# A change to a kernel

A Trainium2 kernel in raw Bass. Each change is traced through the code before it is run; then its result is given, and at the end why.

## The inputs

The reference program's inputs, by name, type and shape:

~~~text
x: float32 [4, 512, 256]
ctx_1024: float32 [4, 64, 256]
mask_Bx1xS2_ik0: int32 [4, 1, 64]
g_xattn: float32 [1]
g_ffn: float32 [1]
L0_xattn_WQ: float32 [256, 256]
L0_xattn_bQ: float32 [256]
L0_xattn_WK: float32 [256, 256]
L0_xattn_bK: float32 [256]
L0_xattn_WV: float32 [256, 256]
L0_xattn_bV: float32 [256]
L0_xattn_WO: float32 [256, 256]
L0_xattn_bO: float32 [256]
L0_ffn_w_gate: float32 [256, 8]
L0_ffn_b_gate: float32 [8]
L0_ffn_W1: float32 [8, 256, 1024]
L0_ffn_b1: float32 [8, 1024]
L0_ffn_W2: float32 [8, 1024, 256]
L0_ffn_b2: float32 [8, 256]
~~~

## The kernel

This version passes the check below. Parts that the changes do not touch are left out, as marked.

~~~python
from contextlib import ExitStack
import numpy as np
import concourse.bass as bass
from concourse import mybir
F32 = mybir.dt.float32
F16 = mybir.dt.float16
BF16 = mybir.dt.bfloat16
I32 = mybir.dt.int32
ALU = mybir.AluOpType
ACT = mybir.ActivationFunctionType
AX = mybir.AxisListType
P = 128
B, S, D = 4, 512, 256
KEYS = 64
HEADS, DK = 16, 16
DC = D // P
N = B * S
TILES = N // P
TPB = S // P
PAIRS = HEADS // 2
PVW = 2 * DK + 2
E, F = 8, 1024
FC = F // P
HALF = F // 2
SLOTS = TILES + E - 1
NONE = N
EPS = 1e-5
SPLIT_AT = 4
POOL_CUTS = 4
PSC = 4096.0
WSC = 16.0
CHUNKS = 2 * E
PLACE = 4 * F
MAGIC = 12582912.0
QUAD = 32
BCH = (F + D) // 2
BROWS = 2 * QUAD + E
C_ID = 0
C_BLK = C_ID + P
C_EM8 = C_BLK + P // DK
C_K128 = C_EM8 + E
C_VAL = C_K128 + TILES
C_ECOL = C_VAL + TILES
C_SLOT = C_ECOL + 1
C_END = C_SLOT + SLOTS
H_UP = 0
H_ONE = H_UP + P
H_IOTA = H_ONE + P
H_END = H_IOTA + P
def flamingo_block(nc, x, ctx, mask_row, mask_col, gates, wq, wk, wv, wo, bias_cols, bias_rows,
                   w_gate, b_gate, w1, w2, b12, c32, c16, out):
    x1_dram = nc.dram_tensor("x1_rows", (N, D), F32, kind="Internal").ap()
    with ExitStack() as stack:
        def sb(name, shape, dt=F32):
            return stack.enter_context(nc.sbuf_tensor(name, shape, dt))
        def sem(name):
            return stack.enter_context(nc.semaphore(name))
        weights = [sb("weights_even", [P, (E + 1) * PLACE], F16), sb("weights_odd", [P, E * PLACE], F16)]
        def w_part(t, odd, n):
            half_places = weights[odd][:, :].rearrange("p (t f) -> p t f", f=PLACE // 2)
            return half_places[:, t - odd + n // 2, n % 2 * F:(n % 2 + 1) * F]
        def w_raw(t, odd, layer):
            half_places = weights[1 - odd][:, :].bitcast(F32).rearrange("p (t f) -> p t f", f=F)
            return half_places[:, t + odd + layer, :]
# ... lines 65 to 72 left out
        c32_sb = sb("c32_sb", [P, C_END])
        c16_sb = sb("c16_sb", [P, H_END], F16)
        ident = c32_sb[:, C_ID:C_ID + P]
        bg_sb = sb("bg_sb", [P, E])
# ... lines 77 to 83 left out
        work_a = sb("work_a", [P, F])
        work_b = sb("work_b", [P, F])
        work_c = sb("work_c", [P, F])
        shifted, probs, probs_t = work_a, work_b, work_c
        h_hi = work_a[:, :].bitcast(F16).rearrange("p (n f) -> p n f", n=2)
        h_lo = work_c[:, :].bitcast(F16).rearrange("p (n f) -> p n f", n=2)
        ctx_sb = work_a[:, 0:2 * D].rearrange("p (r d) -> p r d", r=2)
        ctx_t = work_a[:, 2 * D:4 * D].rearrange("p (c r) -> p c r", c=DC)
        ctx_t2 = work_b[:, :].rearrange("p (c b i k) -> p c b i k", c=DC, b=B, i=2)
        wk_sb = work_c[:, 0:2 * D].rearrange("p (c d) -> p c d", c=DC)
        wv_sb = work_c[:, 2 * D:4 * D].rearrange("p (c d) -> p c d", c=DC)
# ... lines 95 to 108 left out
        xc = sb("xc", [P, D])
        xt_pair = sb("xt_pair", [P, 2, DC, P])
        q_t = sb("q_t", [P, DC, P])
        masked = xc[:, :].rearrange("p (b k) -> p b k", b=B)
# ... lines 113 to 117 left out
        stats = sb("stats", [P, 6])
        mean_var = sb("mean_var", [P, TILES, 2])
        rstd = sb("rstd", [P, TILES])
        x1_now = sb("x1_now", [P, D])
        small = sb("small", [P, 5])
        mv = small[:, 0:2]
        var2 = sb("var2", [P, TILES])
        tail = stage[:, SLOTS * D + SLOTS * P // 2:]
        r_a, r_b, cmp_k = (tail[:, n * P:(n + 1) * P].rearrange("p (t e) -> p t e", e=E) for n in range(3))
        cmp_k = cmp_k.rearrange("p t e -> p (t e)").rearrange("p (e t) -> p e t", e=E)
        cmp_s = tail[:, 3 * P:3 * P + SLOTS * E].rearrange("p (a e) -> p a e", e=E)
        pick_a = tail[:, 3 * P + SLOTS * E:].bitcast(F16)[:, 0:TILES * SLOTS].rearrange(
            "p (t a) -> p t a", t=TILES)
        r_t = sb("r_t", [P, TILES])
        r_u = sb("r_u", [P, TILES])
        prob = sb("prob", [P, TILES])
        onehot = sb("onehot", [P, TILES + 1, E], F16)
        n_tiles = sb("n_tiles", [P, E])
        ends = sb("ends", [P, E])
        base = sb("base", [P, E])
        slot_e = sb("slot_e", [P, SLOTS])
        slot_is = sb("slot_is", [BROWS, SLOTS])
        slot_ei = sb("slot_ei", [P, SLOTS], I32)
        pos = sb("pos", [P, TILES])
        slot_a = sb("slot_a", [P, TILES])
        slot_b = sb("slot_b", [P, TILES])
        pick_b = work_b[:, :].bitcast(F16).rearrange("p (t n) -> p t n", t=TILES)
        picked = early[:, :].bitcast(F16)[:, 0:TILES * 4 * SLOTS].rearrange(
            "p (t n a) -> p t n a", t=TILES, n=4)
        xt3 = work_b[:, :].bitcast(F16)[:, 0:4 * D].rearrange("p (n s c t) -> p n s c t", n=2, s=2, c=DC)
        p_parts = sb("p_parts", [P, 3, TILES], F16)
        table = sb("table", [P, 3, SLOTS])
        idx_out = sb("idx_out", [P, SLOTS], I32)
        idx_in = sb("idx_in", [P, SLOTS], I32)
        gate_p = sb("gate_p", [P, SLOTS])
        b12_f = sb("b12_f", [BROWS, BCH])
        b12_part = sb("b12_part", [BROWS, BCH], BF16)
        b12_rows = sb("b12_rows", [BROWS, F + D], BF16)
        select = stage[0:BROWS, SLOTS * D:].bitcast(BF16)[:, 0:SLOTS * P].rearrange(
            "p (a t) -> p a t", t=P)
        std3, rstd3, unused = (small[:, n:n + 1] for n in (2, 3, 4))
        ps = stack.enter_context(nc.psum_tensor("ps", [P, 8 * 512], F32))
        def bank(n, count=1):
            return ps[:, 512 * n:512 * (n + count)]
        ps_scores = bank(0, 2)
        ps_pt = bank(2, 2)
        ps_x = bank(4)
        ps_out = bank(5)
        ps_pv = bank(6)
        ps_q = bank(7)
        LOGIT = PAIRS * PVW
        ps_logits = ps_pv[:, LOGIT:LOGIT + TILES * E].rearrange("p (t e) -> p t e", e=E)
        ps_rank = ps_q[:, 0:(TILES + 1) * E].rearrange("p (t e) -> p t e", e=E)
        ps_table = ps_out[:, 0:4 * SLOTS]
        ps_h = [bank(0, 2), bank(2, 2)]
        ps_y = bank(5)
        ctx_loaded = sem("ctx_loaded")
        mrow_loaded = sem("mrow_loaded")
        mcol_loaded = sem("mcol_loaded")
# ... lines 177 to 235 left out
        xc_ready = sem("xc_ready")
        var_kept = sem("var_kept")
        x1_stored = sem("x1_stored")
        logits_made = sem("logits_made")
        route = sem("route")
        var2_ready = sem("var2_ready")
        std2_ready = sem("std2_ready")
        lshift_ready = sem("lshift_ready")
# ... lines 244 to 248 left out
        idx_made = sem("idx_made")
        idx_ready = sem("idx_ready")
        ppicks_ready = sem("ppicks_ready")
        ptable_made = sem("ptable_made")
        gate_p_ready = sem("gate_p_ready")
        gathered = sem("gathered")
# ... lines 255 to 260 left out
        turned3 = sem("turned3")
        xt_hi_ready = sem("xt_hi_ready")
# ... lines 263 to 271 left out
        def tile(t):
            return not isinstance(t, int) or 0 <= t < TILES
        def pipeline1(eng, step, before=None):
            for i in range(-2, FULL1[0]):
                if before:
                    before(i)
                step(i, i % 2)
            if before:
                before(FULL1[0])
            with eng.Fori(FULL1[0], FULL1[1] - 1, 2) as i:
                for n in range(2):
                    step(i + n, n)
            for i in range(FULL1[1], TILES + 2):
                if before:
                    before(i)
                step(i, i % 2)
        FULL3 = (1, 1 + (SLOTS - 4) // 2 * 2)
        def slot(a):
            return not isinstance(a, int) or 0 <= a < SLOTS
        def pipeline3(eng, step, before=None):
            for a in range(-3, FULL3[0]):
                if before:
                    before(a)
                step(a, a % 2)
            with eng.Fori(FULL3[0], FULL3[1] - 1, 2) as a:
                for n in range(2):
                    step(a + n, (FULL3[0] + n) % 2)
            for a in range(FULL3[1], SLOTS):
                step(a, a % 2)
        def wait_past(eng, s, value):
            if not isinstance(value, int) or value > 0:
                eng.wait_ge(s, value)
        def spread_keys(eng, b):
            for c in range(DC):
                ins = eng.tensor_tensor(
                    k_blk[:, b, c, :].rearrange("p (h k) -> p h k", k=KEYS),
                    k_m[:, c, b, :].unsqueeze(1).to_broadcast([P, P // DK, KEYS]),
                    c32_sb[:, C_BLK:C_BLK + P // DK].unsqueeze(2).to_broadcast([P, P // DK, KEYS]),
                    ALU.mult)
            return ins
        @block.sync
        def _(sp):
            def load_x(n):
                sp.dma_start(x_sb[:, n * TPB:(n + 1) * TPB, :],
                             x[n * S:(n + 1) * S, :].rearrange("(t p) d -> p t d", p=P)
                             ).then_inc(x_loaded[n], 16)
            def load_biases(n):
                for q in range(3):
                    sp.dma_start(b12_f[q * QUAD:q * QUAD + E, :], b12[:, n * BCH:(n + 1) * BCH]
                                 ).then_inc(b12_loaded, 16)
# ... lines 322 to 337 left out
            def load_weights(t, odd):
                sp.dma_start(w_raw(t, odd, 0), w1[bass.ds(t * P, P), :]).then_inc(w1_loaded, 16)
                sp.dma_start(w_raw(t, odd, 1).rearrange("p (f d) -> p f d", d=D),
                             w2[bass.ds(t * HALF, HALF), :].rearrange("(f p) d -> p f d", p=P)
                             ).then_inc(w2_loaded, 16)
            def last_weights_loaded(t):
                sp.wait_ge(w1_loaded, 16 * t)
                sp.wait_ge(w2_loaded, 16 * t)
            def store_rows(t):
                sp.wait_ge(x1_made, t + 1)
                sp.dma_start(x1_dram[bass.ds(t * P, P), :], x1_now[:, :]).then_inc(x1_stored, 16)
# ... lines 349 to 370 left out
        def _(pool):
            pool.dma_start(mcol_i[:, :], mask_col).then_inc(mcol_loaded, 16)
            pool.dma_start(gates_sb[:, :], gates.partition_broadcast(P)).then_inc(gates_loaded, 16)
            def split_biases(n, k):
                cols = slice(n * BCH, (n + 1) * BCH)
                if k == 0:
                    pool.wait_ge(b12_loaded, 48 * (n + 1))
                    if (n + 1) * BCH == F + D:
                        pool.tensor_scalar(b12_f[:, F - n * BCH:], b12_f[:, F - n * BCH:], WSC, None,
                                           ALU.mult).then_inc(b2_scaled, 1)
                        pool.wait_ge(b2_scaled, 1)
                    ins = pool.tensor_copy(b12_rows[:, cols], b12_f[:, :])
# ... lines 383 to 404 left out
            def add_bias(t):
                pool.wait_ge(xn_ready, t + 1)
                pool.tensor_tensor(x_sb[:, t, :], x_sb[:, t, :], bo_g[:, :], ALU.add
                                   ).then_inc(xb_ready, 1)
            def split_low(t, odd):
                pool.wait_ge(w1_hi_made, t + 1)
                for q in range(POOL_CUTS):
                    cols = slice(q * F // POOL_CUTS, (q + 1) * F // POOL_CUTS)
                    ins = pool.tensor_tensor(w_part(t, odd, 1)[:, cols], w_raw(t, odd, 0)[:, cols],
                                             w_part(t, odd, 0)[:, cols], ALU.subtract)
                ins.then_inc(w1_lo_made, 1)
# ... lines 416 to 435 left out
            last_row = pool.to_reg(N - 1)
            pool.wait_ge(idx_ready, 2)
            pool.wait_ge(x1_stored, 16 * TILES)
            def gather(g):
                wait_past(pool, gathered, 16 * g)
                pool.indirect_dma_start(residual[:, g, :], None, x1_dram,
                                        bass.IndirectOffsetOnAxis(ap=idx_in[:, g:g + 1], axis=0)
                                        ).then_inc(gathered, 16)
            AHEAD = 4
            for g in range(AHEAD):
                gather(g)
            for a in range(SLOTS):
# ... lines 448 to 450 left out
                pool.indirect_dma_start(out, bass.IndirectOffsetOnAxis(ap=idx_out[:, a:a + 1], axis=0),
                                        y_rows[:, :], None, bounds_check=last_row, oob_is_err=False
                                        ).then_inc(scattered, 16)
            pool.wait_ge(scattered, 16 * SLOTS)
        @block.scalar
        def _(act):
# ... lines 457 to 459 left out
            def load_sqrt():
                nc.scalar.activation(unused[:, :], c16_sb[:, H_ONE:H_ONE + 1], ACT.Sqrt)
# ... lines 462 to 464 left out
            def deviations(n, tiles):
                act.wait_ge(var_ready, n)
                nc.scalar.activation(rstd[:, tiles], rstd[:, tiles], ACT.Sqrt).then_inc(std_ready, 1)
# ... lines 468 to 475 left out
            def values():
                act.wait_ge(v_zeroed, 1)
                act.wait_ge(mcol_ready, 1)
                act.wait_ge(v_made, 1)
                for b in range(B):
                    for i in range(2):
                        half = slice(i * KEYS, (i + 1) * KEYS)
                        ins = nc.scalar.activation(
                            v_blk[half, b, :, i * DK:(i + 1) * DK],
                            ps_pt[half, b * D:(b + 1) * D].rearrange("p (j i d) -> p j i d", i=2, d=DK)[:, :, i, :],
                            ACT.Copy, scale=mcol[half, b:b + 1])
                ins.then_inc(v_ready, 1)
            def split_high(t, odd):
                act.wait_ge(w1_loaded, (t + 1) * 16)
                nc.scalar.activation(w_raw(t, odd, 0), w_raw(t, odd, 0), ACT.Copy, scale=WSC
                                     ).then_inc(w1_scaled, 1)
                act.wait_ge(w1_scaled, t + 1)
                wait_past(act, w1_lo_made, t)
                nc.scalar.activation(w_part(t, odd, 0), w_raw(t, odd, 0), ACT.Copy).then_inc(w1_hi_made, 1)
                wait_past(act, w2_lo_made, t)
                act.wait_ge(w2_loaded, (t + 1) * 16)
                nc.scalar.activation(w_part(t, odd, 2), w_raw(t, odd, 1), ACT.Copy, scale=WSC
                                     ).then_inc(w2_hi_made, 1)
            def step(i, odd):
# ... lines 500 to 503 left out
                if tile(i + 2) or tile(i - 2):
                    act.wait_ge(turned_x, i + 3)
                    lo, hi = (0 if tile(i + 2) else 1), (2 if tile(i - 2) else 1)
                    nc.scalar.activation(
                        xt_pair[:, lo:hi, :, :].rearrange("p i c t -> p (i c t)"),
                        ps_x[:, lo * D:hi * D], ACT.Copy).then_inc(copied_x, 1)
                if isinstance(i, int) and i == -1:
                    values()
                if tile(i):
# ... lines 513 to 523 left out
                if tile(i + 1):
                    act.wait_ge(shift_made, i + 2)
                    wait_past(act, turned_p, i * 2 + 2)
                    nc.scalar.activation(probs[:, :], shifted[:, :], ACT.Exp).then_inc(exp_made, 1)
                if isinstance(i, int) and i == 0:
                    deviations(2, slice(TPB, TILES))
                if tile(i - 1):
                    split_high(i - 1, 1 - odd)
            def before(i):
                if i == 0:
                    act.wait_ge(gates_loaded, 16)
                    nc.scalar.activation(tanh_g[:, :], gates_sb[:, :], ACT.Tanh).then_inc(tanh_ready, 1)
                if i == TILES:
                    load_sqrt()
                if i == TILES + 1:
                    act.wait_ge(var2_ready, 1)
                    nc.scalar.activation(r_t[:, :], r_t[:, :], ACT.Sqrt).then_inc(std2_ready, 1)
            pipeline1(act, step, before)
            act.wait_ge(lshift_ready, 1)
            nc.scalar.activation(r_b[:, :, :], r_b[:, :, :], ACT.Exp).then_inc(lexp_ready, 1)
            load_sqrt()
            act.wait_ge(slots_ready, 2)
            def step3(a, odd):
                if slot(a + 2):
                    nc.scalar.activation(select[:, a + 2, :], c16_sb[0:BROWS, H_ONE:H_ONE + P], ACT.Copy,
                                         scale=slot_is[:, bass.ds(a + 2, 1)])
                if slot(a + 1):
                    wait_past(act, y_made, a)
                    for h in range(2):
                        cols = slice(h * HALF, (h + 1) * HALF)
                        act.wait_ge(h_made, (a + 1) * 2 + h + 1)
                        nc.scalar.activation(h_hi[:, 1 - odd, cols], ps_h[1 - odd][:, cols], ACT.Relu
                                             ).then_inc(h_hi_made, 1)
                if slot(a + 2):
                    act.wait_ge(turned3, a + 3)
                    nc.scalar.activation(xt3[:, odd, 0, :, :].rearrange("p c t -> p (c t)"), ps_x[:, 0:D],
                                         ACT.Copy).then_inc(xt_hi_ready, 1)
                if slot(a + 3):
                    act.wait_ge(var3, a + 4)
                    nc.scalar.activation(std3[:, :], std3[:, :], ACT.Sqrt).then_inc(std3_ready, 1)
            pipeline3(act, step3)
        @block.vector
        def _(dve):
            steps = {prep: 0, route: 0}
            def link(s, ins):
                steps[s] += 1
                ins.then_inc(s, 1)
                dve.wait_ge(s, steps[s])
# ... lines 572 to 576 left out
            link(prep, nc.vector.tensor_scalar(mrow[:, :, :].rearrange("p b k -> p (b k)"), mrow_i[:, :],
                                               0.0, None, ALU.not_equal))
            link(prep, nc.vector.tensor_reduce(n_keys[:, :], mrow[:, :, :], AX.X, ALU.add))
            link(prep, nc.vector.reciprocal(inv_keys[:, :], n_keys[:, :]))
            link(prep, nc.vector.tensor_scalar(masked[:, :, :], mrow[:, :, :], -1.0, 1.0, ALU.mult, ALU.add))
            dve.wait_ge(mcol_loaded, 16)
            nc.vector.tensor_scalar(mcol[:, :], mcol_i[:, :], 0.0, None, ALU.not_equal
                                    ).then_inc(mcol_ready, 1)
            dve.wait_ge(mcol_ready, 1)
            dve.wait_ge(v_zeroed, 1)
            for i in range(2):
                half = slice(i * KEYS, (i + 1) * KEYS)
                nc.vector.tensor_copy(
                    v_blk[half, :, :, 2 * DK + i],
                    mcol[half, :].unsqueeze(2).to_broadcast([KEYS, B, PAIRS])).then_inc(ones_spread, 1)
            dve.wait_ge(ctx_copied, 1)
            nc.vector.tensor_copy(
                ctx_t2.rearrange("p c b i k -> p (c b) i k"),
                ctx_t.rearrange("p c r -> p (c r)").rearrange("p (n k) -> p n k", k=KEYS).unsqueeze(2).to_broadcast([P, DC * B, 2, KEYS])
            ).then_inc(ctx_copied, 1)
            def statistics(n):
                dve.wait_ge(x_loaded[n], 16)
                for t in range(n * TPB, (n + 1) * TPB):
                    ins = nc.vector.bn_stats(x_stats[:, t, :], x_sb[:, t, :])
                return ins
            def variances(tiles):
                for t in range(tiles.start, tiles.stop):
                    ins = nc.vector.bn_aggr(mean_var[:, t, :], x_stats[:, t, :])
                link(prep, ins)
                nc.vector.tensor_scalar(rstd[:, tiles], mean_var[:, tiles, 1], EPS, None, ALU.add
                                        ).then_inc(var_ready, 1)
            def inverse_deviations(n, tiles):
                dve.wait_ge(std_ready, n)
                link(prep, nc.vector.reciprocal(rstd[:, tiles], rstd[:, tiles]))
            link(prep, statistics(0))
            variances(slice(0, TPB))
            dve.wait_ge(bcol_loaded, 16)
            nc.vector.tensor_scalar(bq4[:, :], bcol_sb[:, 0:DC], DK ** -0.5, None, ALU.mult
                                    ).then_inc(bq4_ready, 1)
            inverse_deviations(1, slice(0, TPB))
            def normalise(t):
                nc.vector.tensor_scalar(xn[:, :], x_sb[:, t, :], mean_var[:, t, 0:1],
                                        rstd[:, bass.ds(t, 1)], ALU.subtract, ALU.mult
                                        ).then_inc(xn_ready, 1)
            normalise(0)
            statistics(1)
            def by_chunk(v):
                return v.unsqueeze(1).to_broadcast([P, DC, B, KEYS])
            dve.wait_ge(k_copied, DC)
            link(prep, nc.vector.tensor_tensor(k_m[:, :, :, :], k_t[:, :, :, :], by_chunk(mrow[:, :, :]),
                                               ALU.mult))
            link(prep, nc.vector.tensor_reduce(k_sum[:, :], k_m[:, :, :, :].rearrange("p c b k -> p (c b) k"),
                                               AX.X, ALU.add))
            link(prep, nc.vector.tensor_tensor(k_mean[:, :, :], k_sum[:, :].rearrange("p (c b) -> p c b", c=DC),
                                               inv_keys[:, :].unsqueeze(1).to_broadcast([P, DC, B]), ALU.mult))
            link(prep, nc.vector.tensor_tensor(
                k_t[:, :, :, :], by_chunk(masked[:, :, :]),
                k_mean[:, :, :].unsqueeze(3).to_broadcast([P, DC, B, KEYS]), ALU.mult))
            nc.vector.tensor_tensor(k_m[:, :, :, :], k_m[:, :, :, :], k_t[:, :, :, :], ALU.add
                                    ).then_inc(keys_mixed, 1)
            dve.wait_ge(keys_mixed, 1)
            spread_keys(nc.vector, 0).then_inc(keys_ready, 1)
            def step(i, odd):
                if tile(i + 1):
# ... lines 641 to 645 left out
                    nc.vector.tensor_tensor(shifted[:, :].rearrange("p (h k) -> p h k", k=KEYS), s,
                                            row_max[:, :].unsqueeze(2).to_broadcast([P, HEADS, KEYS]),
                                            ALU.subtract).then_inc(shift_made, 1)
                if tile(i - 2):
                    dve.wait_ge(w2_hi_made, i - 1)
                    nc.vector.scalar_tensor_tensor(w_part(i - 2, odd, 3), w_raw(i - 2, odd, 1), WSC,
                                                   w_part(i - 2, odd, 2), ALU.mult, ALU.subtract
                                                   ).then_inc(w2_lo_made, 1)
                if tile(i - 1):
# ... lines 655 to 657 left out
                    nc.vector.scalar_tensor_tensor(
                        x1_now[:, :], ps_out[:, 0:D], tanh_g[:, 0:1], x_sb[:, i - 1, :],
                        ALU.mult, ALU.add).then_inc(x1_made, 1)
                    dve.wait_ge(x1_made, i)
                    nc.vector.bn_stats(stats[:, :], x1_now[:, :]).then_inc(x1_stats, 1)
                    dve.wait_ge(x1_stats, i)
                if isinstance(i, int) and i == TPB - 3:
                    inverse_deviations(2, slice(TPB, TILES))
                if tile(i + 3):
                    if not isinstance(i, int) or i + 3 > 0:
                        dve.wait_ge(turned_x, i + 3)
                    normalise(i + 3)
                if tile(i - 1):
                    nc.vector.bn_aggr(mv[:, :], stats[:, :]).then_inc(x1_aggr, 1)
                    if tile(i - 2):
                        dve.wait_ge(turned_x, i + 3)
                    dve.wait_ge(x1_aggr, i)
                    nc.vector.tensor_scalar(xc[:, :], x1_now[:, :], mv[:, 0:1],
                                            None, ALU.subtract).then_inc(xc_ready, 1)
                    nc.vector.tensor_copy(var2[:, bass.ds(i - 1, 1)], mv[:, 1:2]).then_inc(var_kept, 1)
                if tile(i):
                    dve.wait_ge(pv_made, i + 1)
                    pv = ps_pv[:, 0:LOGIT].rearrange("p (j n) -> p j n", n=PVW)
                    nc.vector.reciprocal(inv_den[:, :, :], pv[:, :, 2 * DK:PVW]).then_inc(inv_made, 1)
                    dve.wait_ge(inv_made, i + 1)
                    nc.vector.tensor_tensor(
                        attn[:, :].rearrange("p (j i d) -> p j i d", i=2, d=DK),
                        pv[:, :, 0:2 * DK].rearrange("p j (i d) -> p j i d", i=2),
                        inv_den[:, :, :].unsqueeze(3).to_broadcast([P, PAIRS, 2, DK]),
                        ALU.mult).then_inc(attn_made, 1)
            def before(i):
                if i == -1:
                    statistics(2)
                if i == 0:
                    link(prep, statistics(3))
                    variances(slice(TPB, TILES))
                    dve.wait_ge(tanh_ready, 1)
                    nc.vector.tensor_scalar(bo_g[:, :], brow_sb[:, 1, :], tanh_g[:, 0:1], None, ALU.mult
                                            ).then_inc(bo_ready, 1)
            pipeline1(dve, step, before)
            dve.wait_ge(gate_loaded, 48)
            dve.wait_ge(var_kept, TILES)
            nc.vector.tensor_scalar(r_t[:, :], var2[:, :], EPS, None, ALU.add
                                    ).then_inc(var2_ready, 1)
            dve.wait_ge(std2_ready, 1)
            link(route, nc.vector.reciprocal(r_t[:, :], r_t[:, :]))
            dve.wait_ge(logits_made, TILES)
            def by_tile(v):
                return v.unsqueeze(2).to_broadcast([P, TILES, E])
            def by_expert(v):
                return v.unsqueeze(1).to_broadcast([P, TILES, E])
            link(route, nc.vector.tensor_tensor(r_a[:, :, :], ps_logits, by_tile(r_t[:, :]), ALU.mult))
            link(route, nc.vector.tensor_tensor(r_a[:, :, :], r_a[:, :, :], by_expert(bg_sb[:, :]), ALU.add))
            link(route, nc.vector.tensor_reduce(r_u[:, :], r_a[:, :, :], AX.X, ALU.max))
            nc.vector.tensor_tensor(r_b[:, :, :], r_a[:, :, :], by_tile(r_u[:, :]), ALU.subtract
                                    ).then_inc(lshift_ready, 1)
            link(route, nc.vector.tensor_tensor(r_a[:, :, :], r_a[:, :, :], by_tile(r_u[:, :]), ALU.is_equal))
            link(route, nc.vector.tensor_tensor(r_a[:, :, :], r_a[:, :, :],
                                                by_expert(c32_sb[:, C_EM8:C_EM8 + E]), ALU.mult))
            link(route, nc.vector.tensor_reduce(r_u[:, :], r_a[:, :, :], AX.X, ALU.min))
            link(route, nc.vector.tensor_scalar(r_u[:, :], r_u[:, :], -1.0, None, ALU.min))
            nc.vector.tensor_tensor(onehot[:, 0:TILES, :], by_tile(r_u[:, :]),
                                    by_expert(c32_sb[:, C_EM8:C_EM8 + E]), ALU.is_equal
                                    ).then_inc(onehot_ready, 1)
            dve.wait_ge(lexp_ready, 1)
            link(route, nc.vector.tensor_reduce(r_t[:, :], r_b[:, :, :], AX.X, ALU.add))
            link(route, nc.vector.reciprocal(prob[:, :], r_t[:, :]))
            dve.wait_ge(rank_made, 1)
            dve.wait_ge(onehot_ready, 1)
            link(route, nc.vector.tensor_tensor(
                cmp_k[:, :, :], ps_rank[:, TILES, :].unsqueeze(2).to_broadcast([P, E, TILES]),
                c32_sb[:, C_K128:C_K128 + TILES].unsqueeze(1).to_broadcast([P, E, TILES]), ALU.is_gt))
            link(route, nc.vector.tensor_reduce(n_tiles[:, :], cmp_k[:, :, :], AX.X, ALU.add))
            link(route, nc.vector.tensor_tensor_scan(ends[:, :], c16_sb[:, H_ONE:H_ONE + E], n_tiles[:, :],
                                                     0.0, ALU.mult, ALU.add))
            link(route, nc.vector.tensor_tensor(base[:, :], ends[:, :], n_tiles[:, :], ALU.subtract))
            link(route, nc.vector.scalar_tensor_tensor(r_a[:, :, :], by_expert(base[:, :]), float(P),
                                                       ps_rank[:, 0:TILES, :], ALU.mult, ALU.add))
            link(route, nc.vector.tensor_tensor(r_a[:, :, :], r_a[:, :, :], onehot[:, 0:TILES, :], ALU.mult))
            link(route, nc.vector.tensor_reduce(pos[:, :], r_a[:, :, :], AX.X, ALU.add))
            link(route, nc.vector.tensor_scalar(slot_a[:, :], pos[:, :], 1.0 / P, -(P - 1) / (2.0 * P),
                                                ALU.mult, ALU.add))
            link(route, nc.vector.tensor_scalar(slot_a[:, :], slot_a[:, :], MAGIC, MAGIC, ALU.add, ALU.subtract))
            link(route, nc.vector.scalar_tensor_tensor(slot_b[:, :], slot_a[:, :], -float(P), pos[:, :],
                                                       ALU.mult, ALU.add))
            link(route, nc.vector.tensor_tensor(
                pick_a[:, :, :], slot_a[:, :].unsqueeze(2).to_broadcast([P, TILES, SLOTS]),
                c32_sb[:, C_SLOT:C_SLOT + SLOTS].unsqueeze(1).to_broadcast([P, TILES, SLOTS]), ALU.is_equal))
            nc.vector.tensor_tensor(
                picked[:, :, 0, :], pick_a[:, :, :],
                c32_sb[:, C_VAL:C_VAL + TILES].unsqueeze(2).to_broadcast([P, TILES, SLOTS]), ALU.mult
            ).then_inc(picks_ready, 1)
            for t in range(TILES):
                nc.vector.tensor_scalar(pick_b[:, t, :], c16_sb[:, H_IOTA:H_IOTA + P], slot_b[:, t:t + 1], None,
                                        ALU.is_equal).then_inc(picks_ready, 1)
            dve.wait_ge(idx_made, 1)
            nc.vector.tensor_scalar(idx_in[:, :], ps_table[:, 0:SLOTS], float(NONE), float(N - 1),
                                    ALU.add, ALU.min).then_inc(idx_ready, 1)
            nc.vector.tensor_scalar(idx_out[:, :], ps_table[:, 0:SLOTS], float(NONE), None, ALU.add
                                    ).then_inc(idx_ready, 1)
            link(route, nc.vector.tensor_tensor(
                cmp_s[:, :, :], c32_sb[:, C_SLOT:C_SLOT + SLOTS].unsqueeze(2).to_broadcast([P, SLOTS, E]),
                ends[:, :].unsqueeze(1).to_broadcast([P, SLOTS, E]), ALU.is_ge))
            link(route, nc.vector.tensor_reduce(slot_e[:, :], cmp_s[:, :, :], AX.X, ALU.add))
            link(route, nc.vector.tensor_scalar(slot_e[:, :], slot_e[:, :], float(E - 1), None, ALU.min))
            nc.vector.tensor_scalar(slot_is[:, :], slot_e[0:BROWS, :], c32_sb[0:BROWS, C_ECOL:C_ECOL + 1],
                                    WSC, ALU.is_equal, ALU.mult).then_inc(slots_ready, 1)
            nc.vector.tensor_scalar(slot_ei[:, :], slot_e[:, :], 1.0, None, ALU.mult
                                    ).then_inc(slots_ready, 1)
            link(route, nc.vector.tensor_copy(p_parts[:, 0, :], prob[:, :]))
            link(route, nc.vector.tensor_tensor(prob[:, :], prob[:, :], p_parts[:, 0, :], ALU.subtract))
            link(route, nc.vector.tensor_scalar(prob[:, :], prob[:, :], PSC, None, ALU.mult))
            link(route, nc.vector.tensor_copy(p_parts[:, 1, :], prob[:, :]))
            link(route, nc.vector.tensor_tensor(p_parts[:, 2, :], prob[:, :], p_parts[:, 1, :], ALU.subtract))
            for n in range(3):
                nc.vector.tensor_tensor(
                    picked[:, :, 1 + n, :], pick_a[:, :, :],
                    p_parts[:, n, :].unsqueeze(2).to_broadcast([P, TILES, SLOTS]), ALU.mult
                ).then_inc(ppicks_ready, 1)
            def step3(a, odd):
                def low_of_hidden(h):
                    cols = slice(h * HALF, (h + 1) * HALF)
                    dve.wait_ge(h_hi_made, (a + 1) * 2 + h + 1)
                    nc.vector.scalar_tensor_tensor(h_lo[:, 1 - odd, cols], ps_h[1 - odd][:, cols], 0.0,
                                                   h_hi[:, 1 - odd, cols], ALU.max, ALU.subtract
                                                   ).then_inc(h_lo_made, 1)
                if slot(a + 3):
                    dve.wait_ge(gathered, (a + 4) * 16)
                    nc.vector.bn_stats(stats[:, :], residual[:, a + 3, :]).then_inc(st3, 1)
                    dve.wait_ge(st3, a + 4)
                if slot(a + 1):
                    low_of_hidden(0)
                    low_of_hidden(1)
                if slot(a + 2):
                    dve.wait_ge(xt_hi_ready, a + 3)
                    nc.vector.tensor_tensor(xt3[:, odd, 1, :, :].rearrange("p c t -> p (c t)"), ps_x[:, 0:D],
                                            xt3[:, odd, 0, :, :].rearrange("p c t -> p (c t)"), ALU.subtract
                                            ).then_inc(xt_lo_ready, 1)
                if slot(a + 3):
                    nc.vector.bn_aggr(mv[:, :], stats[:, :]).then_inc(ag3, 1)
                    dve.wait_ge(ag3, a + 4)
                    nc.vector.tensor_scalar(std3[:, :], mv[:, 1:2], EPS, None, ALU.add).then_inc(var3, 1)
                    dve.wait_ge(std3_ready, a + 4)
                    nc.vector.reciprocal(rstd3[:, :], std3[:, :]).then_inc(rs3, 1)
                    dve.wait_ge(rs3, a + 4)
                    if not isinstance(a, int) or a + 3 > 0:
                        dve.wait_ge(turned3, a + 3)
                    nc.vector.tensor_scalar(xn[:, :], residual[:, a + 3, :], mv[:, 0:1], rstd3[:, :],
                                            ALU.subtract, ALU.mult).then_inc(xn3_ready, 1)
                if slot(a):
                    dve.wait_ge(y_made, a + 1)
                    wait_past(dve, scattered, a * 16)
                    nc.vector.scalar_tensor_tensor(y_rows[:, :], ps_y[:, 0:D], gate_p[:, bass.ds(a, 1)],
                                                   residual[:, a, :], ALU.mult, ALU.add
                                                   ).then_inc(y_ready, 1)
            def before3(a):
                if a == -2:
                    dve.wait_ge(ptable_made, 1)
                    link(route, nc.vector.tensor_copy(table[:, :, :].rearrange("p n a -> p (n a)"),
                                                      ps_table[:, SLOTS:4 * SLOTS]))
                    link(route, nc.vector.tensor_tensor(table[:, 1, :], table[:, 1, :], table[:, 2, :],
                                                        ALU.add))
                    link(route, nc.vector.scalar_tensor_tensor(table[:, 0, :], table[:, 1, :], 1.0 / PSC,
                                                               table[:, 0, :], ALU.mult, ALU.add))
                    nc.vector.tensor_scalar(gate_p[:, :], table[:, 0, :], tanh_g[:, 1:2], 1.0 / (WSC * WSC),
                                            ALU.mult, ALU.mult).then_inc(gate_p_ready, 1)
                    dve.wait_ge(gate_p_ready, 1)
            pipeline3(dve, step3, before3)
        @block.tensor
        def _(pe):
            pe.wait_ge(ctx_loaded, 32)
            for c in range(DC):
                for r in range(2):
                    mm = pe.transpose(ps_x[:, c * D + r * P:c * D + (r + 1) * P],
                                      ctx_sb[:, r, c * P:(c + 1) * P], ident)
            mm.then_inc(ctx_turned, 1)
            pe.wait_ge(wk_loaded, 16)
            pe.wait_ge(ctx_copied, 1)
            for o in range(DC):
                for c in range(DC):
                    mm = pe.matmul(ps_out[:, o * D:(o + 1) * D], wk_sb[:, c, o * P:(o + 1) * P],
                                   ctx_t[:, c, :], start=(c == 0), stop=(c == DC - 1))
            mm.then_inc(k_made, 1)
            def step(i, odd):
                if tile(i + 1):
                    pe.wait_ge(q_copied, (i + 2) * DC)
                    wait_past(pe, shift_made, i + 1)
# ... lines 845 to 853 left out
                if tile(i + 2) or tile(i - 2):
# ... lines 855 to 863 left out
                    mm.then_inc(turned_x, 1)
                if isinstance(i, int) and i == 0:
                    pe.wait_ge(v_ready, 1)
                    pe.wait_ge(ones_spread, 2)
# ... lines 868 to 881 left out
                if tile(i + 2):
                    for o in range(DC):
                        for c in range(DC):
                            mm = pe.matmul(ps_q[:, o * P:(o + 1) * P], wq_sb[:, c, o * P:(o + 1) * P],
                                           xt_pair[:, 0, c, :], start=(c == 0), stop=(c == DC - 1))
                    mm.then_inc(q_made, 1)
                if tile(i - 2):
                    if not tile(i - 1):
                        pe.wait_ge(attn_made, TILES)
                    for c in range(DC):
                        mm = pe.matmul(ps_logits[:, i - 2, :], xt_pair[:, 1, c, :], wg_sb[:, c, :],
                                       start=(c == 0), stop=(c == DC - 1))
                    mm.then_inc(logits_made, 1)
# ... lines 895 to 907 left out
                    pe.wait_ge(ctx_copied, 2)
                    for b in range(B):
                        pe.matmul(ps_pt[:, b * D:(b + 1) * D], ones, brow_sb[0:1, 0, :], start=True, stop=False)
                        for c in range(DC):
                            mm = pe.matmul(ps_pt[:, b * D:(b + 1) * D],
                                           ctx_t2[:, c, b, :, :].rearrange("p i k -> p (i k)"),
                                           wv_sb[:, c, :], start=False, stop=(c == DC - 1))
                    mm.then_inc(v_made, 1)
                    pe.wait_ge(keys_ready, 1)
                if i == 1:
                    pe.wait_ge(k_copied, DC)
                    pe.wait_ge(wo_loaded, 16)
                if i == FULL1[0]:
                    pe.wait_ge(keys_spread, B - 1)
                    pe.wait_ge(gate_loaded, 48)
            pipeline1(pe, step, before)
            pe.wait_ge(onehot_ready, 1)
            flat = onehot[:, :, :].rearrange("p t e -> p (t e)")
            rank = ps_rank.rearrange("p t e -> p (t e)")
            pe.matmul(rank, c16_sb[:, H_UP:H_UP + P], flat, start=True, stop=False)
            for s in range(1, TILES + 1):
                mm = pe.matmul(rank[:, s * E:], c16_sb[:, H_ONE:H_ONE + P], flat[:, 0:(TILES + 1 - s) * E],
                               start=False, stop=(s == TILES))
            mm.then_inc(rank_made, 1)
            for t in range(TILES):
                pe.wait_ge(picks_ready, t + 2)
                mm = pe.matmul(ps_table[:, 0:SLOTS], pick_b[:, t, :], picked[:, t, 0, :],
                               start=(t == 0), stop=(t == TILES - 1))
            mm.then_inc(idx_made, 1)
            pe.wait_ge(ppicks_ready, 3)
            pe.wait_ge(idx_ready, 2)
            for t in range(TILES):
                mm = pe.matmul(ps_table[:, SLOTS:4 * SLOTS], pick_b[:, t, :],
                               picked[:, t, 1:4, :].rearrange("p n a -> p (n a)"),
                               start=(t == 0), stop=(t == TILES - 1))
            mm.then_inc(ptable_made, 1)
            pe.wait_ge(slots_ready, 2)
            pe.wait_ge(b12_step, 12)
            pe.wait_ge(w1_lo_made, E * DC)
            pe.wait_ge(w2_lo_made, E * 2)
            expert_of = [pe.alloc_register(f"expert_{n}") for n in range(2)]
            by_expert = [w[:, 0:E * PLACE].rearrange("p (e f) -> p e f", e=E) for w in weights]
            def part(expert, n, chunk, cols):
                return by_expert[chunk][:, expert, n * F + cols.start:n * F + cols.stop]
            def load_expert(a, odd):
                pe.reg_load(expert_of[odd], slot_ei[0:1, bass.ds(a, 1)])
            load_expert(0, 0)
            load_expert(1, 1)
            def step3(a, odd):
                if slot(a + 1):
                    e = pe.snap(expert_of[1 - odd], min_val=0, max_val=E - 1)
                    pe.wait_ge(xt_lo_ready, a + 2)
                    wait_past(pe, h_lo_made, a * 2)
                    x_hi, x_lo = xt3[:, 1 - odd, 0, :, :], xt3[:, 1 - odd, 1, :, :]
                    for f in range(FC):
                        cols = slice(f * P, (f + 1) * P)
                        o = ps_h[1 - odd][:, cols]
                        pe.matmul(o, b12_rows[:, cols], select[:, a + 1, :], start=True, stop=False)
                        for c in range(DC):
                            w_hi = part(e, 0, c, cols)
                            pe.matmul(o, w_hi, x_hi[:, c, :], start=False, stop=False)
                            pe.matmul(o, w_hi, x_lo[:, c, :], start=False, stop=False)
                        for c in range(DC):
                            mm = pe.matmul(o, part(e, 1, c, cols), x_hi[:, c, :],
                                           start=False, stop=(c == DC - 1))
                        if f % (FC // 2) == FC // 2 - 1:
                            mm.then_inc(h_made, 1)
                if slot(a + 2):
                    pe.wait_ge(xn3_ready, a + 3)
                    for c in range(DC):
                        mm = pe.transpose(ps_x[:, c * P:(c + 1) * P], xn[:, c * P:(c + 1) * P], ident)
                    mm.then_inc(turned3, 1)
                if slot(a):
                    e = pe.snap(expert_of[odd], min_val=0, max_val=E - 1)
                    wait_past(pe, y_ready, a)
                    if isinstance(a, int) and a == 0:
                        pe.wait_ge(gate_p_ready, 1)
                    y = ps_y[:, 0:D]
                    pe.matmul(y, select[:, a, :], b12_rows[:, F:F + D], start=True, stop=False)
                    for f in range(FC):
                        if f % (FC // 2) == 0:
                            pe.wait_ge(h_lo_made, a * 2 + f // (FC // 2) + 1)
                        if f == FC // 2 and slot(a + 2):
                            load_expert(a + 2, odd)
                        chunk, col = f // (FC // 2), (f % (FC // 2)) * D
                        w_hi = part(e, 2, chunk, slice(col, col + D))
                        w_lo = part(e, 3, chunk, slice(col, col + D))
                        pe.matmul(y, h_hi[:, odd, f * P:(f + 1) * P], w_hi, start=False, stop=False)
                        pe.matmul(y, h_hi[:, odd, f * P:(f + 1) * P], w_lo, start=False, stop=False)
                        mm = pe.matmul(y, h_lo[:, odd, f * P:(f + 1) * P], w_hi,
                                       start=False, stop=(f == FC - 1))
                    mm.then_inc(y_made, 1)
            pipeline3(pe, step3)
def constants():
    c32 = np.zeros((P, C_END), np.float32)
    p = np.arange(P)
    c32[:, C_ID:C_ID + P] = np.eye(P)
    c32[:, C_BLK:C_BLK + P // DK] = p[:, None] // DK == np.arange(P // DK)
    c32[:, C_EM8:C_EM8 + E] = np.arange(E) - E
    c32[:, C_K128:C_K128 + TILES] = P * np.arange(TILES)
    c32[:, C_VAL:C_VAL + TILES] = p[:, None] + P * np.arange(TILES) - NONE
    c32[:, C_ECOL] = np.where(p % QUAD < E, p % QUAD, -1)
    c32[:, C_SLOT:C_SLOT + SLOTS] = np.arange(SLOTS)
    c16 = np.zeros((P, H_END), np.float16)
    c16[:, H_UP:H_UP + P] = p[:, None] < p
    c16[:, H_ONE:H_ONE + P] = 1
    c16[:, H_IOTA:H_IOTA + P] = p
    return c32, c16
def kernel(**inputs):
    import concourse.bacc as bacc
    from concourse.bass_utils import run_bass_kernel_spmd
    a = {k: np.asarray(v) for k, v in inputs.items()}
    pre, ffn = "L0_xattn_", "L0_ffn_"
    mask = a["mask_Bx1xS2_ik0"].reshape(B, KEYS)
    c32, c16 = constants()
    arrays = {
        "x": a["x"].reshape(N, D),
        "ctx": a["ctx_1024"].reshape(B * KEYS, D),
        "mask_row": mask.reshape(B * KEYS),
        "mask_col": np.concatenate([mask.T, mask.T]),
        "gates": np.concatenate([a["g_xattn"], a["g_ffn"]]),
        "wq": a[pre + "WQ"], "wk": a[pre + "WK"], "wv": a[pre + "WV"], "wo": a[pre + "WO"],
# ... lines 1030 to 1038 left out
    aps = [nc.dram_tensor(k, v.shape, mybir.dt.from_np(v.dtype), kind="ExternalInput").ap()
           for k, v in arrays.items()]
    out = nc.dram_tensor("out", (N, D), F32, kind="ExternalOutput").ap()
# ... lines 1042 to 1045 left out
~~~

## The check

Each version is built for the chip and then run in the instruction-level simulator with its race detector on. The run must end, and the outputs must be finite and agree with the reference within bounds. A version can fail by a data race, a semaphore race, a deadlock, NaN or inf, wrong values, a read of memory that it has not written, or a refusal by the build. The simulator fills memory that was never written with NaN and refuses most reads of bytes that still belong to an earlier tile.

## Change 1, to the kernel above

~~~diff
--- before.py
+++ after.py
@@ -694,11 +694,12 @@
                     dve.wait_ge(tanh_ready, 1)
                     nc.vector.tensor_scalar(bo_g[:, :], brow_sb[:, 1, :], tanh_g[:, 0:1], None, ALU.mult
                                             ).then_inc(bo_ready, 1)
+                if i == TILES + 1:
+                    dve.wait_ge(var_kept, TILES)
+                    nc.vector.tensor_scalar(r_t[:, :], var2[:, :], EPS, None, ALU.add
+                                            ).then_inc(var2_ready, 1)
             pipeline1(dve, step, before)
             dve.wait_ge(gate_loaded, 48)
-            dve.wait_ge(var_kept, TILES)
-            nc.vector.tensor_scalar(r_t[:, :], var2[:, :], EPS, None, ALU.add
-                                    ).then_inc(var2_ready, 1)
             dve.wait_ge(std2_ready, 1)
             link(route, nc.vector.reciprocal(r_t[:, :], r_t[:, :]))
             dve.wait_ge(logits_made, TILES)
@@ -769,11 +770,6 @@
             link(route, nc.vector.tensor_scalar(prob[:, :], prob[:, :], PSC, None, ALU.mult))
             link(route, nc.vector.tensor_copy(p_parts[:, 1, :], prob[:, :]))
             link(route, nc.vector.tensor_tensor(p_parts[:, 2, :], prob[:, :], p_parts[:, 1, :], ALU.subtract))
-            for n in range(3):
-                nc.vector.tensor_tensor(
-                    picked[:, :, 1 + n, :], pick_a[:, :, :],
-                    p_parts[:, n, :].unsqueeze(2).to_broadcast([P, TILES, SLOTS]), ALU.mult
-                ).then_inc(ppicks_ready, 1)
             def step3(a, odd):
                 def low_of_hidden(h):
                     cols = slice(h * HALF, (h + 1) * HALF)
@@ -812,6 +808,12 @@
                                                    ).then_inc(y_ready, 1)
             def before3(a):
                 if a == -2:
+                    for n in range(3):
+                        nc.vector.tensor_tensor(
+                            picked[:, :, 1 + n, :], pick_a[:, :, :],
+                            p_parts[:, n, :].unsqueeze(2).to_broadcast([P, TILES, SLOTS]), ALU.mult
+                        ).then_inc(ppicks_ready, 1)
+                if a == 0:
                     dve.wait_ge(ptable_made, 1)
                     link(route, nc.vector.tensor_copy(table[:, :, :].rearrange("p n a -> p (n a)"),
                                                       ps_table[:, SLOTS:4 * SLOTS]))
@@ -934,13 +936,6 @@
                 mm = pe.matmul(ps_table[:, 0:SLOTS], pick_b[:, t, :], picked[:, t, 0, :],
                                start=(t == 0), stop=(t == TILES - 1))
             mm.then_inc(idx_made, 1)
-            pe.wait_ge(ppicks_ready, 3)
-            pe.wait_ge(idx_ready, 2)
-            for t in range(TILES):
-                mm = pe.matmul(ps_table[:, SLOTS:4 * SLOTS], pick_b[:, t, :],
-                               picked[:, t, 1:4, :].rearrange("p n a -> p (n a)"),
-                               start=(t == 0), stop=(t == TILES - 1))
-            mm.then_inc(ptable_made, 1)
             pe.wait_ge(slots_ready, 2)
             pe.wait_ge(b12_step, 12)
             pe.wait_ge(w1_lo_made, E * DC)
@@ -987,7 +982,7 @@
                     for f in range(FC):
                         if f % (FC // 2) == 0:
                             pe.wait_ge(h_lo_made, a * 2 + f // (FC // 2) + 1)
-                        if f == FC // 2 and slot(a + 2):
+                        if f == FC - 2 and slot(a + 2):
                             load_expert(a + 2, odd)
                         chunk, col = f // (FC // 2), (f % (FC // 2)) * D
                         w_hi = part(e, 2, chunk, slice(col, col + D))
@@ -997,7 +992,16 @@
                         mm = pe.matmul(y, h_lo[:, odd, f * P:(f + 1) * P], w_hi,
                                        start=False, stop=(f == FC - 1))
                     mm.then_inc(y_made, 1)
-            pipeline3(pe, step3)
+            def before3(a):
+                if a == 0:
+                    pe.wait_ge(ppicks_ready, 3)
+                    pe.wait_ge(idx_ready, 2)
+                    for t in range(TILES):
+                        mm = pe.matmul(ps_table[:, SLOTS:4 * SLOTS], pick_b[:, t, :],
+                                       picked[:, t, 1:4, :].rearrange("p n a -> p (n a)"),
+                                       start=(t == 0), stop=(t == TILES - 1))
+                    mm.then_inc(ptable_made, 1)
+            pipeline3(pe, step3, before3)
 def constants():
     c32 = np.zeros((P, C_END), np.float32)
     p = np.arange(P)
~~~

### Trace

1. Hunks in order.
- Hunk 1: the `var_kept` wait and `r_t = var2 + EPS` (`var2_ready`) move into the vector `before(i)` at `i == TILES + 1`.
- Hunk 2: the three writes of `picked[:, :, 1 + n, :]` (`ppicks_ready`) leave the routing block.
- Hunk 3: they reappear in vector `before3` at `a == -2`; the `table`/`gate_p` block (`ptable_made`, `gate_p_ready`, bank 5) moves to `a == 0`.
- Hunk 4: the waits on `ppicks_ready`, `idx_ready` and the matmuls into `ps_table[:, 23:92]` leave the tensor stream's pre-pipeline part.
- Hunk 5: `load_expert(a + 2, odd)` moves from `f == 4` to `f == 6`.
- Hunk 6: the matmuls of hunk 4, reading `pick_b` and `picked`, go into a tensor `before3` at `a == 0`.

2. Constants: TILES = 16, SLOTS = 23, FC = 8, FULL3 = (1, 19). `pipeline3` calls `before(a)` for a = -3, -2, -1, 0, so both new hooks at 0 are reached.

3. Hunk 1, counts. Is `var_kept` at 16 when `before(17)` waits? It is incremented under `tile(i - 1)`, for i = 1..16, on the same engine, so the sixteenth increment is issued in step 16. The last loop of `pipeline1` runs to i = 17 and calls `before`; the scalar engine already relies on `i == TILES + 1` there. FULL1 is defined in lines left out. The wait also orders the last write of `var2` before the read.

4. Hunk 1, neighbours. The scalar `before(17)` waits `var2_ready` and writes `r_t`; the vector engine reads it after `dve.wait_ge(std2_ready, 1)`. Vector step 17 has only `tile(i - 2)`, which waits `w2_hi_made >= 16`, given by `split_high(15)` in scalar step 16. No cycle forms, and `r_t` is untouched in step 17.

5. Hunk 3, the `picked` writes. Inputs `pick_a` and `p_parts` are written under `link(route, ...)`, which waits on completion. Does step -3 disturb them? It writes `stats`, `mv`, `std3`, `rstd3`, `xn` only. `pick_a` lies in `stage` beyond `SLOTS * D + SLOTS * P // 2`; `select` covers 23 × 128 bf16 = 1472 words from `SLOTS * D`, and 23 × 128 // 2 = 1472, so the two are disjoint. The definitions of `early`, `residual` and `y_rows` are left out.

6. Hunk 6, the moved read of `pick_b`. The lines that define it:
`pick_b = work_b[:, :].bitcast(F16).rearrange("p (t n) -> p t n", t=TILES)`
`xt3 = work_b[:, :].bitcast(F16)[:, 0:4 * D].rearrange("p (n s c t) -> p n s c t", n=2, s=2, c=DC)`
`work_b` holds 1024 fp32, or 2048 fp16, per partition. `pick_b[:, t, :]` is fp16 columns 128t..128t+127. `xt3` is columns 0..1023, the same bytes as `pick_b` for t = 0..7. Who writes these bytes before the moved matmuls run?

7. Writers of `xt3`.
- Step a = -2 (odd = 0): the scalar engine waits `turned3 >= 1` and writes `xt3[:, 0, 0]`, columns 0..255 (t = 0, 1). The vector engine waits `xt_hi_ready >= 1` and writes `xt3[:, 0, 1]`, columns 256..511 (t = 2, 3).
- Step a = -1 (odd = 1): the scalar engine waits `h_made` 1 and 2, then `turned3 >= 2`, and writes columns 512..767 (t = 4, 5). The vector engine waits `xt_hi_ready >= 2` and writes columns 768..1023 (t = 6, 7), raising `xt_lo_ready` to 2.

8. In the passing version the table matmuls were issued ahead of the first transpose that raises `turned3`. The Trainium skill, TensorE: Matmul & The Clock Gate, states that matmuls start and end in program order, so every `xt3` write followed those reads. The change issues them after tensor steps -3, -2 and -1, which removes that order.

9. Order after the change, first half. Tensor step -1 has `slot(0)` and runs `pe.wait_ge(xt_lo_ready, a + 2)`, value 1. That increment follows `xt_hi_ready >= 1`. Both step -2 writes have completed before `before3(0)`. The reads for t = 0..3 are ordered and receive transposed activations in place of one-hot rows: wrong gate values on every schedule.

10. Second half. Tensor step -1 ends with the transposes that raise `turned3` to 2. That releases the scalar write of columns 512..767, and through it the vector write of columns 768..1023. The tensor engine goes straight into `before3(0)`, whose waits are `ppicks_ready >= 3` and `idx_ready >= 2`. The first is raised in vector `before3(-2)`, the second before the pipeline; both precede the step -1 writes. The wait that covers those writes, `xt_lo_ready >= 2`, stands in tensor step 0, after the table matmuls.

11. The opposite order. Does the scalar write wait for the reads? The scalar `step3` waits only on `y_made`, `h_made`, `turned3`, `var3`; at a = -1 the values 2, 2 and `var3 >= 3` all come from instructions issued ahead of the table matmuls. The vector engine waits `ptable_made` in `before3(0)`, after its step -1 write. So the matmul reads of `pick_b[:, 4..7, :]` and the writes of `xt3[:, 1]` are unordered both ways: a race on SBUF `work_b`, structural on every schedule.

12. Bank 5. The table matmuls wait `idx_ready >= 2`, so the vector reads of `ps_table[:, 0:23]` are complete. The copy out waits `ptable_made`; the first `y` matmul waits `gate_p_ready >= 1`, which follows the linked copy. No earlier step touches `ps_y`, since `slot(a)` first holds at 0. This bank stays guarded.

13. Deadlock? Tensor `before3(0)` needs `ppicks_ready`, raised after vector step -3, which needs `gathered >= 16` and `std3_ready >= 1`, neither depending on the table. Vector `before3(0)` needs `ptable_made`, after tensor step -1, which needs `xt_lo_ready >= 1` (vector step -2) and `xn3_ready >= 2` (vector step -2). Tensor step 0 needs `xt_lo_ready >= 2`, `xn3_ready >= 3` from vector step -1 and then `gate_p_ready`. All are producible in order. The removed waits of hunk 4 travel with their matmuls.

14. Hunk 5. `load_expert(a + 2, odd)` rewrites `expert_of[odd]` mid-loop while `e` is a snapped value. It still runs once per slot, for a = 0..20, ahead of the snap in step a + 1, where `expert_of[1 - odd]` names that register. `slot_ei` is covered by `pe.wait_ge(slots_ready, 2)`. Matmuls for f = 6, 7 use `e`, taken before the load.

15. Weighing. Two faults come from the alias of `pick_b` and `xt3`: ordered corruption of t = 0..3, and unordered read against write for t = 4..7. The corrupt data is finite fp16 activations, and its effect reaches the output only at the final comparison. The unordered pair occurs at slot 0, during the run, with the race detector on. The forecast is a data race on `work_b`, with wrong values next.

Verdict before the run: it fails with a data race (chance of passing: 2 in 100).

### Result

The version failed with a data race.

~~~text
RaceCondition: Single-core race (core 0)
WRITE(work_b) without proper synchronization with prior op READ(work_b) which is PE instruction #630, but this WRITE is only synchronized with PE instructions through #625.
Prior Instruction I-2661 :  PE Matmult out=[dt.float32@ps_set+2583:[[4096, 128], [1, 69]]] in=[dt.float16@weights_even_set+35207:[[36864, 128], [1, 69]], dt.float16@work_b_set+512:[[2048, 128], [1, 128]]] start_tensor_calc=False stop_tensor_calc=False tile_size=(128, 128) tile_position=(0, 0) 
Current Instruction I-1048 : ACT Activation wait:S[turned3]>=2 out=[dt.float16@work_b_set+512:[[2048, 128], [1, 256]]] in=[dt.float32@ps_set+2048:[[4096, 128], [1, 256]], 0, 1, 0] func=ActivationFunctionType.Copy  update:S[xt_hi_ready]++1
~~~

## Trying a fix

Steps 10 and 11 found this: PE #630 reads `pick_b[:, 4, :]` at work_b+512, while the ACT write, released by `turned3` at 2, is ordered only through #625. Step 9's overwrite needs curing too. `before3(-2)` is the latest hook ahead of every releasing transpose.

~~~diff
--- before.py
+++ after.py
@@ -994,5 +994,5 @@
                     mm.then_inc(y_made, 1)
             def before3(a):
-                if a == 0:
+                if a == -2:
                     pe.wait_ge(ppicks_ready, 3)
                     pe.wait_ge(idx_ready, 2)
~~~

Tensor step -3 issues nothing, so the table matmuls now precede both transposes that release `xt3` writes, and all sixteen `pick_b` tiles stay whole. The new wait needs vector step -3, which needs `gathered` and `std3_ready` but no transpose, so no cycle forms. Bank 5 still has `idx_ready`, `ptable_made` and `gate_p_ready`. The left-out definition of `early` is the small remaining risk, so a pass is likely. Chance of passing: 94 in 100.

The patched version passed the check.

In the simulator the patched version ran with no race reported and its values within the bounds; it was not run on a chip. The patch cures the fault by order. It gives up the matmuls' move past tensor steps -2 and -1, but keeps them after the `slots_ready`, `b12_step` and weight waits. The other hunks were tested only together, and `early` stays unprinted.

## Why change 1 failed

The rule comes from the code and the message: a write must be ordered, for instance by a wait or a chain of waits, after every earlier read of the same bytes. Before the change, the reads' place ahead of the transposes gave `turned3` that cover.

A chip would be harmed (not run): `pe.wait_ge(xt_lo_ready, a + 2)` puts the overwrite of t = 0..3 ahead of the moved table matmuls on every schedule.

The trace in hindsight. The forecast of the change was right, by the real cause. Steps 6 and 10 decided it.

One claim in step 11 is false: "`var3 >= 3` all come from instructions issued ahead of the table matmuls". The third `var3` increment follows `dve.wait_ge(xt_hi_ready, a + 3)`, value 2, so it comes after the racing scalar write. The scalar wait for it also stands after that write, so the finding holds.

Steps 3 and 4 rested partly on left-out lines, step 5 on the unprinted `early`, step 14 on `snap` keeping its value. The patched version keeps those hunks and passed, which supports them in the simulator only. Step 9's corruption is shown by no result, since the failing run reported only the race.

To carry over. When a read is moved later into a pipeline, list every other view of the same buffer and check whether the steps it now follows write those bytes. Then check that each write that must come after the read is still ordered after it, since the old protection may have been only the read's position ahead of the instruction that raises the semaphore on which the write waits.
